# A change to a kernel

A Trainium2 kernel in raw Bass. Each change is traced through the code before it is run; then its result is given, and at the end why.

## The inputs

From the reference program:

~~~python
kernel_name = 'mk_recurrent_d2_jaxref_r8_7eb036'
~~~

The reference program's inputs, by name, type and shape:

~~~text
L0_attn_x: float32 [32, 256, 128]
L0_attn_Wq: float32 [128, 128]
L0_attn_Wk: float32 [128, 128]
L0_attn_Wv: float32 [128, 128]
L0_attn_Wo: float32 [128, 128]
L0_ffn_centroids: float32 [8, 128]
L0_ffn_ln_g: float32 [8, 128]
L0_ffn_ln_b: float32 [8, 128]
L0_ffn_W1: float32 [8, 128, 512]
L0_ffn_b1: float32 [8, 512]
L0_ffn_W2: float32 [8, 512, 128]
L0_ffn_b2: float32 [8, 128]
L1_attn_w_r: float32 [128, 128]
L1_attn_w_k: float32 [128, 128]
L1_attn_w_v: float32 [128, 128]
L1_attn_w_g: float32 [128, 128]
L1_attn_w_o: float32 [128, 128]
L1_attn_time_maa_k: float32 [128]
L1_attn_time_maa_v: float32 [128]
L1_attn_time_maa_r: float32 [128]
L1_attn_time_maa_g: float32 [128]
L1_attn_time_decay: float32 [16]
L1_attn_time_faaaa: float32 [16]
L1_attn_ln_g: float32 [128]
L1_attn_ln_b: float32 [128]
L1_ffn_gate_w: float32 [128, 8]
L1_ffn_gate_b: float32 [8]
L1_ffn_w1: float32 [8, 128, 512]
L1_ffn_b1: float32 [8, 512]
L1_ffn_w2: float32 [8, 512, 128]
L1_ffn_b2: float32 [8, 128]
~~~

## The kernel

This version passes the check below. Parts that the changes do not touch are left out, as marked.

~~~python
from collections import namedtuple
from contextlib import ExitStack
import concourse.bass as bass
from concourse import mybir
ALU = mybir.AluOpType
ACT = mybir.ActivationFunctionType
F32 = mybir.dt.float32
I32 = mybir.dt.int32
U32 = mybir.dt.uint32
AX = mybir.AxisListType
P = 128
B, L, D = 32, 256, 128
TOK = B * L
NT = TOK // P
GT = 4
G = NT // GT
GW = GT * P
E, F = 8, 512
FC = F // P
HEADS, HN = 16, 8
SLOT = 256
HALVES = SLOT // P
CHOICES = (1, 2)
TILES = tuple(TOK * c // SLOT + E - 1 for c in CHOICES)
MAXT = max(TILES)
THR = TOK // SLOT
ROW = D + 2
NO_TOKEN = 2 * TOK
FILL = 16
FILLS = tuple(-(-t * SLOT // (P * FILL)) for t in TILES)
YB = 4
DVE_TILES = 2
PT, PAIRS = 2 * GT, G // 2
GOT_BEFORE = (16 * PAIRS // 2,) * 2 + (0,) * 2
CHOSEN_EARLY = NT - 2 * PT
LN_EPS = 1e-5
DEN_EPS = 1e-6
GN_EPS = 1e-5 * 64
HUGE = 3.0e38
ENGINES = 5
WB = 4
COL_PARAMS = 16 * 11
PARAMS = 16 * 12
LOADS_BEFORE = ((0,) * WB, tuple((TILES[0] + WB - 1 - q) // WB for q in range(WB)))
CREDIT = 2
WORDS = 11012
C_B1 = (0, E * FC)
C_LNG = 2 * E * FC
C_LNB = C_LNG + E
C_CENT = C_LNB + E
C_MAA = C_CENT + E
C_GNG = C_MAA + 4
C_GNB = C_GNG + 1
class Steps:
    def __init__(self, sem, per=0):
        self.sem, self.per, self.base, self.n = sem, per, 0, 0
    def at(self, i):
        assert self.n in (0, self.per), (self.n, self.per)
        self.base, self.n = i * self.per, 0
    def one(self):
        self.n += 1
        return 1
    def all(self):
        return self.base + self.n
def program(nc, a, out):
    with ExitStack() as ctx:
        def sb(name, shape, dt=F32):
            return ctx.enter_context(nc.sbuf_tensor(name, shape, dt))
        def sem(name):
            return ctx.enter_context(nc.semaphore(name))
        X = sb("X", [P, NT, D])
        XN = sb("XN", [P, NT, D])
        S = sb("S", [P, NT, D])
        XN2 = sb("XN2", [P, NT, D])
        KV = [XN2[:, par * NT // 2:(par + 1) * NT // 2, :].rearrange("p a b -> p (a b)") for par in range(2)]
        TOEP = sb("TOEP", [P, HEADS, 2 * P])
        COLS = sb("COLS", [P, P])
        IDENT = sb("IDENT", [P, P])
        UPPER = sb("UPPER", [P, P])
        ONES = sb("ONES", [P, P])
        BLOCK = sb("BLOCK", [P, D + HEADS])
        ZERO4 = sb("ZERO4", [P, 1])
        EPSC = sb("EPSC", [P, 3])
        IE8 = sb("IE8", [P, E])
        ITHR = sb("ITHR", [P, THR])
        ITILE = sb("ITILE", [P, MAXT])
        TAG = sb("TAG", [P, NT, 2])
        DST = sb("DST", [P, WB, HALVES], U32)
        TD = sb("TD", [P, HEADS])
        TU = sb("TU", [P, HEADS])
        LW = sb("LW", [P, HEADS])
        GB = sb("GB", [P, E])
        GWT = sb("GWT", [P, E])
        WA = sb("WA", [P, 4, D])
        WT = sb("WT", [P, 5, D])
        B2 = sb("B2", [P, E, D])
        MX = sb("MX", [P, 2, NT])
        IDX = sb("IDX", [P, NT])
        CNT = sb("CNT", [P, 4, E])
        TE = sb("TE", [P, MAXT], I32)
        TEF = sb("TEF", [P, MAXT])
        POSF = sb("POSF", [P, NT])
        POS = sb("POS", [P, 2, NT], U32)
        WTS = sb("WTS", [P, 3, NT])
        ARENA = sb("ARENA", [P, WORDS])
        def carve(space=None, begin=0):
            space = ARENA if space is None else space
            at, words = [begin], space.shape[-1]
            def take(*shape):
                n = 1
                for s in shape:
                    n *= s
                v = space[:, at[0]:at[0] + n]
                at[0] += n
                assert at[0] <= words, at[0]
                if len(shape) == 2:
                    v = v.rearrange("p (a b) -> p a b", a=shape[0])
                if len(shape) == 3:
                    v = v.rearrange("p (a b c) -> p a b c", a=shape[0], b=shape[1])
                return v
            return take
        PS = ctx.enter_context(nc.psum_tensor("PS", [P, 8, 512], F32))
        disp = [nc.dram_tensor(f"disp{la}", (FILLS[la] * P * FILL, ROW), F32, kind="Internal").ap() for la in range(2)]
        ybuf = nc.dram_tensor("ybuf", (3 * TOK + P * FILL, D), F32, kind="Internal").ap()
        x_dram = a["L0_attn_x"].rearrange("b (h p) d -> p (b h) d", p=P)
        out_dram = out.rearrange("b (h p) d -> p (b h) d", p=P)
        phase_done = sem("phase_done")
        passed = sem("passed")
        td_in = sem("td_in")
        cols_in = sem("cols_in")
        params_in = sem("params_in")
        wt_turned = sem("wt_turned")
        b2_in = sem("b2_in")
        rows_zeroed = sem("rows_zeroed")
        consts_made = sem("consts_made")
        pool_steps = sem("pool_steps")
        cols_turned = sem("cols_turned")
        cols_kept = sem("cols_kept")
        zero_filled = sem("zero_filled")
        ranks_kept = sem("ranks_kept")
        slots_made = sem("slots_made")
        lw_made = sem("lw_made")
        exp_made = sem("exp_made")
        toep_cut = sem("toep_cut")
        x_in = [sem(f"x_in{i}") for i in range(2)]
        out_done = sem("out_done")
        def some(layer, names):
            names = names.split()
            return namedtuple("Sems", names)(*(sem(f"{n}_{layer}") for n in names))
        LNS = [some(la, "ln_steps var_made sd_made rs_made xn_made xn_kept xn_turned xt_made logits_made lg_kept")
               for la in range(2)]
        w1_made = sem("w1_made")
        xp_made = sem("xp_made")
        nb_made, xn2_kept = sem("nb_made"), sem("xn2_kept")
        RT = [some(la, "rt_steps onehot_made ranks_made w_exp") for la in range(2)]
        SC = [some(la, "staged0 staged1 slots_staged sent0 sent1") for la in range(2)]
        w_in = [sem(f"w_in{q}") for q in range(WB)]
        rows_in = [sem(f"rows_in{q}") for q in range(WB)]
        got = [sem(f"got{q}") for q in range(YB)]
        FF = [some(la, "turned xf_made h_made "
                       "hid_made y_made dst_steps b2_made par_made y_kept y_out0 y_out1") for la in range(2)]
        CB = [some(la, "u_steps u_made silu_made post_steps x_made") for la in range(2)]
        AT = some("a0", "xs_in0 xs_in1 turned xt_made qkv_made ek_made eq_made v_made phi_steps phi_made "
                        "aug_made masked num_made out_steps out_made o_turned ot_kept s_made s_kept")
        RW = some("a1", "xs_in0 xs_in1 turned xt_made mix_steps mixed kv_proj r_proj g_made k_kept v_kept r_kept "
                        "g_kept kv_made chunk_steps prod_made red_made gn_steps sq_in sq_made "
                        "sd_in sd_made yn_made yt_made ya_made yg_made s_made s_kept pad_zeroed")
        def rounds(eng, first, count, body, ways=2, turns=1):
            with eng.Fori(0, count // (ways * turns)) as it:
                for u in range(ways * turns):
                    q = (first + u) % ways
                    body(it * (ways * turns) + (first + u), q, it * turns + (first + u) // ways)
        def tile_rounds(eng, first, end, body):
            start = first
            while start < WB or (end - start) % WB:
                body(start, start % WB, start // WB)
                start += 1
            rounds(eng, start, end - start, body, WB)
        def hold(eng, s, value):
            eng.wait_ge(s, value)
            eng.sem_inc(passed, 1)
        def barrier(eng, n):
            eng.drain().then_inc(phase_done, 1)
            eng.wait_ge(phase_done, ENGINES * n)
        def row(arr, g, j):
            return arr[:, bass.ds(g * GT + j, 1), :].rearrange("p a d -> p (a d)")
        def grp(arr, g):
            return arr[:, bass.ds(g * GT, GT), :]
        t1 = carve()
        XN_ST = [t1(GT, D) for _ in range(2)]
        XT_ST = [t1(GT, P) for _ in range(2)]
        ST = [t1(2 * GT, 6) for _ in range(2)]
        SM = [t1(9, 2 * GT) for _ in range(2)]
        X_COLS, N_COLS, BOTH_COLS = slice(0, GT), slice(GT, 2 * GT), slice(0, 2 * GT)
        EMPTY = S[:].rearrange("p a d -> p (a d)")[:, 0:FILL * ROW]
        ROWS = t1(P)
        WNAT = t1(5, D)
        EXPO = S[:].rearrange("p a d -> p (a d)")[:, 24 * D:26 * D]
        t2 = carve(S[:].rearrange("p a d -> p (a d)"), NT * D // 2 - 512)
        LG = t2(NT, E)
        RA, RB, RC, RD = [t2(NT, E) for _ in range(4)]
        RTH = t2(E, THR)
        RTT = t2(MAXT, E)
        RONE = t2(NT)
        OH = [t2(NT, E) for _ in range(2)]
        t3 = carve()
        A_XS = [t3(GT, D) for _ in range(2)]
        A_XT = [t3(GT, P) for _ in range(2)]
        A_E = t3(GT, P)
        A_E2 = t3(GT, P)
        A_KF = [t3(GT, D) for _ in range(2)]
        A_VA = [t3(GT, D + HEADS) for _ in range(2)]
        A_QF = [t3(GW) for _ in range(2)]
        A_M = t3(2, D + HEADS)
        A_DD = t3(GT, HEADS)
        A_O = t3(GT, D)
        A_OT = t3(GW)
        A_ND = PS[:, 5:7, :].rearrange("p b (j c) -> p (b j) c", j=2)
        A_NUM, A_DEN = A_ND[:, :, 0:D], A_ND[:, :, D:D + HEADS]
        t4 = carve()
        F_W1 = [t4(F) for _ in range(WB)]
        F_W2 = [t4(FC, D) for _ in range(WB)]
        F_D = [t4(HALVES, ROW) for _ in range(WB)]
        F_C = [t4(HALVES) for _ in range(2)]
        F_X = [t4(SLOT) for _ in range(2)]
        F_H = [t4(FC, SLOT) for _ in range(2)]
        F_Y = [t4(HALVES, D) for _ in range(2)]
        F_PAR = [t4(FC + 2) for _ in range(2)]
        F_B2 = [t4(D) for _ in range(2)]
        t7 = carve()
        M_Y = [t7(PT, D) for _ in range(2)]
        M_W = [t7(PT, D) for _ in range(2)]
        M_N = [t7(PT, D) for _ in range(2)]
        M_T = [t7(PT, P) for _ in range(2)]
        M_ST = [t7(PT, 6) for _ in range(2)]
        M_SM = [t7(8, PT) for _ in range(2)]
        t5 = carve()
        C_Y = [t5(2 * GT, D) for _ in range(YB)]
        C_U = [t5(GT, D) for _ in range(2)]
        C_S = [t5(GT, D) for _ in range(2)]
        C_T = [t5(GT, D) for _ in range(2)]
        t6 = carve()
        R_XS = [t6(GT, D) for _ in range(2)]
        R_XT = [t6(2, L + 1) for _ in range(2)]
        R_MIX = t6(4, GW)
        R_K, R_V = [t6(GW) for _ in range(2)]
        R_R = [t6(GW) for _ in range(2)]
        R_G = [t6(GW) for _ in range(2)]
        R_P = [t6(1024), B2[:].rearrange("p e d -> p (e d)")]
        R_Y = [t6(GW) for _ in range(2)]
        R_YC = t6(GW)
        R_SQ = t6(GW)
        R_YN = t6(GT, D)
        R_XX = R_YN.rearrange("p a b -> p (a b)")
        R_YA = R_YC
        R_YG = WA[:].rearrange("p a d -> p (a d)")
        R_SM = t6(4, 64)
        STAGE = [sb(f"STAGE{i}", [P, GT, ROW]) for i in range(2)]
        POS_ST = [sb(f"POS_ST{i}", [P, 2, GT], U32) for i in range(2)]
        def load_b2(sp, la):
            src = a[f"L{la}_ffn_b2"].rearrange("(o e) d -> o (e d)", o=1).to_broadcast([P, E * D])
            sp.dma_start(B2[:].rearrange("p e d -> p (e d)"), src).then_inc(b2_in, 16)
        def sp_attention_loads(sp, la, dst, sems, turned, src, ahead):
            sc = SC[la]
            n = 16 * GT * CHOICES[la]
            def load(i, par, use):
                hold(sp, turned, i + 1)
                sp.dma_start(dst[par], grp(XN, i)).then_inc(sems[par], 16)
            def stage(g, par, use, first=False):
                if not first:
                    hold(sp, (sc.sent0, sc.sent1)[par], n * use)
                sp.dma_start(STAGE[par][:, :, 0:D], grp(src, g)).then_inc((sc.staged0, sc.staged1)[par], 16)
            def both(g, par, use):
                load(g + ahead, (par + ahead) % 2, use)
                stage(g, par, use)
            for i in range(ahead):
                load(i, i % 2, 0)
            for g in range(2):
                load(g + ahead, (g + ahead) % 2, 0)
                stage(g, g, 0, True)
            rounds(sp, 2, G - 2 - ahead, both)
            for g in range(G - ahead, G):
                stage(g, g % 2, g // 2)
# ... lines 284 to 334 left out
            def store(t, q, use):
                hold(pool, f.y_kept, t + CREDIT + 1)
                for h in range(HALVES):
                    pool.indirect_dma_start(
                        out=ybuf, out_offset=bass.IndirectOffsetOnAxis(ap=DST[:, q, h:h + 1], axis=0),
                        in_=F_Y[q % 2][:, h, :], in_offset=None).then_inc((f.y_out0, f.y_out1)[q % 2], 16)
# ... lines 341 to 343 left out
        def weight(i, g):
            return WTS[:, i, bass.ds(g * GT, GT)].unsqueeze(2).to_broadcast([P, GT, D])
        def pool_combine(pool):
            def second_choice(g, q, use):
                hold(pool, got[q], GOT_BEFORE[q] + 16 * CHOICES[1] * (use + 1))
                y = C_Y[q][:, GT:2 * GT, :]
                pool.tensor_tensor(y, y, weight(1, g), ALU.mult).then_inc(w1_made, 1)
            def result(g, par):
                hold(pool, CB[1].post_steps, g + 1)
                pool.tensor_tensor(grp(X, g), C_T[par], grp(X, g), ALU.add).then_inc(CB[1].x_made, 1)
            def body(g, q, use):
                second_choice(g, q, use)
                result(g - 2, q % 2)
# ... lines 357 to 371 left out
            def store(g):
                hold(sp, CB[1].x_made, g + CREDIT + 1)
                sp.dma_start(out_dram[:, bass.ds(g * GT, GT), :], grp(X, g)).then_inc(out_done, 16)
            def body(g, q, use):
                fetch(g, q, use)
                store(g - YB - 1)
# ... lines 378 to 386 left out
        def sp_fetch_pairs(sp):
            rows = ybuf[0:TOK, :].rearrange("(n p) d -> p n d", p=P)
            def fetch(i, par, use, first=False):
                if not first:
                    hold(sp, CB[0].silu_made, i - 1)
                sp.dma_start(M_Y[par], rows[:, bass.ds(i * PT, PT), :]).then_inc(got[par], 16)
            for i in range(2):
                fetch(i, i, 0, True)
            rounds(sp, 2, PAIRS - 2, fetch)
        def pair(arr, i):
            return arr[:, bass.ds(i * PT, PT), :]
# ... lines 398 to 412 left out
            def add(i, par, use):
                hold(pool, got[par], 16 * (use + 1))
                pool.tensor_tensor(M_Y[par], M_Y[par], pair(XN, i), ALU.add).then_inc(CB[0].u_made, 1)
            def result(i, par):
                hold(pool, CB[0].post_steps, i + 1)
                pool.tensor_tensor(pair(X, i), pair(X, i), M_W[par], ALU.add).then_inc(CB[0].x_made, 1)
            def body(i, par, use):
                result(i - 1, 1 - par)
                add(i + 2, par, use + 1)
# ... lines 422 to 451 left out
            def body(i, par, use):
                turn(i, par)
                logits(i - 1, 1 - par)
# ... lines 455 to 458 left out
        def pe_ranks(pe, la):
            r = RT[la]
            pe.wait_ge(r.onehot_made, 1)
            oh = RA.rearrange("p t e -> p (t e)")
            pe.matmul(PS[:, 4, :], UPPER[:], oh, start=True, stop=True)
            pe.matmul(PS[:, 5, :], ONES[:], oh, start=True, stop=True).then_inc(r.ranks_made, 1)
# ... lines 465 to 468 left out
            def turn(g, par, use):
                pe.wait_ge(xs_in[par], 16 * (use + 1))
                pe.wait_ge(AT.xt_made, g)
                for j in range(GT):
                    last = pe.transpose(PS[:, 0, j * P:(j + 1) * P], A_XS[par][:, j, :], IDENT[:])
                last.then_inc(AT.turned, 1)
# ... lines 475 to 499 left out
            def turn_back(g):
                pe.wait_ge(AT.out_made, g + 1)
                pe.wait_ge(AT.s_kept, g)
                for j in range(GT):
                    last = pe.transpose(PS[:, 7, j * P:(j + 1) * P], A_O[:, j, :], IDENT[:])
                last.then_inc(AT.o_turned, 1)
            def final(g):
                pe.wait_ge(AT.ot_kept, g + 1)
                for j in range(GT):
                    last = pe.matmul(PS[:, 7, j * D:(j + 1) * D], A_OT[:, j * P:(j + 1) * P], WA[:, 3, :],
                                     start=True, stop=True)
                last.then_inc(AT.s_made, 1)
            def body(g, par, use, first=False, left=2):
                if left > 0:
                    project(g + 1, 1 - par)
                if first:
                    pe.wait_ge(ranks_kept, 1)
                sums(g, par)
                if not first:
                    turn_back(g - 1)
                if left > 1:
                    turn(g + 2, par, use + 1)
                apply(g, par)
                if not first:
                    final(g - 1)
# ... lines 525 to 566 left out
            def body(t, q, use):
                turn(t + 1, (q + 1) % WB, use + (q + 1) // WB)
                hidden(t, q, use)
                result(t - 1, (q - 1) % WB, use + (q - 1) // WB)
# ... lines 571 to 601 left out
            def project_g(g):
                pe.wait_ge(RW.xt_made, g + 2 if not isinstance(g, int) or g + 2 <= G else G)
                pe.matmul(PS[:, 0, :], WT[:, 3, :], R_MIX[:, 3, :], start=True, stop=True).then_inc(RW.g_made, 1)
# ... lines 605 to 616 left out
            def turn_back(g):
                pe.wait_ge(RW.yn_made, g + 1)
                pe.wait_ge(RW.k_kept, g + 3 if not isinstance(g, int) or g + 3 <= G else G)
                for j in range(GT):
                    last = pe.transpose(PS[:, 1, j * P:(j + 1) * P], R_YN[:, j, :], IDENT[:])
                last.then_inc(RW.yt_made, 1)
# ... lines 623 to 629 left out
            def body(g, par, use, has=(1, 1, 1, 1)):
                chunk(g, par, 0)
                chunk(g, par, 1)
                if has[2] and has[1]:
                    project_kvr(g + 1, not has[0])
                chunk(g, par, 2)
                if has[0]:
                    final(g - 2)
                if has[3]:
                    turn(g + 2, par, use + 1)
                chunk(g, par, 3)
                if has[2]:
                    project_g(g + 1)
                if has[1]:
                    turn_back(g - 1)
# ... lines 645 to 649 left out
            pe.wait_ge(ranks_kept, 2)
            project_kvr(1, True)
            all_groups(pe, body)
            final(G - 2)
            turn_back(G - 1)
            final(G - 1)
        def all_groups(eng, body):
            body(0, 0, 0, (0, 0, 1, 1))
            body(1, 1, 0, (0, 1, 1, 1))
            rounds(eng, 2, G - 4, body, turns=2)
            body(G - 2, (G - 2) % 2, (G - 2) // 2, (1, 1, 1, 0))
            body(G - 1, (G - 1) % 2, (G - 1) // 2, (1, 1, 0, 0))
        def act_norm(act):
            s = LNS[0]
            act.sem_inc(s.xn_kept, CREDIT)
            act.sem_inc(s.xt_made, CREDIT)
            act.sem_inc(xn2_kept, CREDIT)
            def root(i, par, cols):
                act.wait_ge(s.var_made, i + 1)
                nc.scalar.activation(SM[par][:, 6, cols], SM[par][:, 5, cols], ACT.Sqrt).then_inc(s.sd_made, 1)
            def keep(i, par, use):
                hold(act, s.xn_made, i + 1)
                hold(act, xp_made, 2 * i + 2)
                nc.scalar.activation(grp(XN, use + par * (G // 2)), XN_ST[par], ACT.Copy).then_inc(s.xn_kept, 1)
                act.wait_ge(s.xn_turned, i + CREDIT + 1)
                act.wait_ge(s.logits_made, i + 1)
                nc.scalar.activation(XT_ST[par].rearrange("p a b -> p (a b)"), PS[:, par, :], ACT.Copy
                                     ).then_inc(s.xt_made, 1)
            def second(i, par, use):
                act.wait_ge(nb_made, i - 1)
                for j in range(GT):
                    last = nc.scalar.activation(
                        row(XN2, use - 1 + par * (G // 2), j), row(XN, use - 1 + par * (G // 2), j), ACT.Identity,
                        bias=SM[par][:, 8, GT + j:GT + j + 1], scale=SM[par][:, 7, GT + j:GT + j + 1])
                last.then_inc(xn2_kept, 1)
            def body(i, par, use):
                root(i, par, BOTH_COLS)
                second(i - 1, 1 - par, use + par - 1)
                keep(i - 1, 1 - par, use + par - 1)
            root(0, 0, X_COLS)
            act.wait_ge(cols_turned, 1)
            nc.scalar.activation(COLS[:], PS[:, 0, 0:P], ACT.Copy).then_inc(cols_kept, 1)
            root(1, 1, X_COLS)
            keep(0, 0, 0)
            root(2, 0, BOTH_COLS)
            keep(1, 1, 0)
            rounds(act, 3, G - 4, body, turns=2)
            body(G - 1, 1, G // 2 - 1)
            root(G, 0, N_COLS)
            second(G - 1, 1, G // 2 - 1)
            keep(G - 1, 1, G // 2 - 1)
            root(G + 1, 1, N_COLS)
            second(G, 0, G // 2)
            second(G + 1, 1, G // 2)
        def act_merge(act):
            b, s = CB[0], LNS[1]
            act.sem_inc(b.x_made, CREDIT)
            act.sem_inc(s.xn_kept, CREDIT)
            act.sem_inc(s.xt_made, CREDIT)
            def silu(i, par):
                act.wait_ge(b.u_made, i + 1)
                act.wait_ge(b.x_made, i + 1)
                nc.scalar.activation(M_W[par], M_Y[par], ACT.Silu).then_inc(b.silu_made, 1)
            def root(i, par):
                act.wait_ge(s.var_made, i + 1)
                nc.scalar.activation(M_SM[par][:, 6, :], M_SM[par][:, 5, :], ACT.Sqrt).then_inc(s.sd_made, 1)
            def keep(i, par):
                hold(act, s.xn_made, i + 1)
                nc.scalar.activation(pair(XN, i), M_N[par], ACT.Copy).then_inc(s.xn_kept, 1)
                act.wait_ge(s.xn_turned, i + CREDIT + 1)
                act.wait_ge(s.logits_made, i + 1)
                nc.scalar.activation(M_T[par].rearrange("p (b a) c -> p b (a c)", b=2),
                                     PS[:, 2 * par:2 * par + 2, :], ACT.Copy).then_inc(s.xt_made, 1)
            def body(i, par, use):
                silu(i + 1, 1 - par)
                keep(i - 3, 1 - par)
                root(i - 1, 1 - par)
            silu(0, 0)
            silu(1, 1)
            for i in (1, 2):
                silu(i + 1, (i + 1) % 2)
                root(i - 1, (i - 1) % 2)
            rounds(act, 3, PAIRS - 4, body)
            keep(PAIRS - 4, 0)
            root(PAIRS - 2, 0)
            keep(PAIRS - 3, 1)
            root(PAIRS - 1, 1)
            keep(PAIRS - 2, 0)
            keep(PAIRS - 1, 1)
        def act_linear_attention(act):
            def keep_turned(g, par):
                act.wait_ge(AT.turned, g + CREDIT + 1)
                nc.scalar.activation(A_XT[par].rearrange("p a b -> p (a b)"), PS[:, 0, :], ACT.Copy
                                     ).then_inc(AT.xt_made, 1)
            def exps(g, par):
                act.wait_ge(AT.qkv_made, g + 1)
                kv = PS[:, 2:4, :].rearrange("p b (j c d) -> p (b j) c d", c=2, d=D)
                nc.scalar.activation(A_E, kv[:, :, 0, :], ACT.Exp).then_inc(AT.ek_made, 1)
                nc.scalar.activation(A_VA[par][:, :, 0:D], kv[:, :, 1, :], ACT.Copy).then_inc(AT.v_made, 1)
                nc.scalar.activation(A_E2.rearrange("p a b -> p (a b)"), PS[:, 1, :], ACT.Exp
                                     ).then_inc(AT.eq_made, 1)
            def keep_out(g):
                act.wait_ge(AT.o_turned, g + 1)
                nc.scalar.activation(A_OT, PS[:, 7, :], ACT.Copy).then_inc(AT.ot_kept, 1)
            def keep_s(g):
                hold(act, AT.s_made, g + CREDIT + 1)
                nc.scalar.activation(grp(S, g), PS[:, 7, :].rearrange("p (a d) -> p a d", d=D), ACT.Copy
                                     ).then_inc(AT.s_kept, 1)
            def body(g, par, use, first=False, left=2):
                if left > 0:
                    exps(g + 1, 1 - par)
                if not first:
                    keep_out(g - 1)
                if left > 1:
                    keep_turned(g + 2, par)
                if not first:
                    keep_s(g - 1)
            def decays(heads):
                act.wait_ge(lw_made, 2)
                for h in heads:
                    nc.scalar.activation(TOEP[:, h, :], EXPO, ACT.Exp, scale=LW[:, h:h + 1]).then_inc(exp_made, 1)
            keep_turned(0, 0)
            exps(0, 0)
            keep_turned(1, 1)
            decays(range(12))
            body(0, 0, 0, first=True)
            decays(range(12, HEADS))
            body(1, 1, 0)
            rounds(act, 2, G - 4, body, turns=2)
            body(G - 2, 0, G // 2 - 1, left=1)
            body(G - 1, 1, G // 2 - 1, left=0)
            keep_out(G - 1)
            keep_s(G - 1)
        def act_experts(act, la, func):
            f = FF[la]
            act.sem_inc(f.hid_made, CREDIT)
            def body(t, q, use):
                par = q % 2
                act.wait_ge(f.h_made, t + CREDIT + 1)
                act.wait_ge(f.par_made, t + 1)
                act.wait_ge(f.y_made, t + 1)
                for c in range(FC):
                    last = nc.scalar.activation(
                        F_H[par][:, c, :], PS[:, 2 + 2 * par + c // 2, (c % 2) * SLOT:(c % 2 + 1) * SLOT],
                        func, bias=F_PAR[par][:, c:c + 1])
                last.then_inc(f.hid_made, 1)
            tile_rounds(act, 0, TILES[la], body)
        def act_combine(act):
            b = CB[1]
            def body(g, par, use):
                act.wait_ge(b.u_made, g + 1)
                act.wait_ge(b.x_made, g + 1)
                nc.scalar.activation(C_S[par], C_U[par], ACT.Silu).then_inc(b.silu_made, 1)
            rounds(act, 0, G, body)
        def act_recurrence(act):
            def keep_turned(g, par):
                act.wait_ge(RW.turned, g + CREDIT + 1)
                nc.scalar.activation(R_XT[par][:, :, 1:L + 1], PS[:, 0, :].rearrange("p (s t) -> p s t", s=2),
                                     ACT.Copy).then_inc(RW.xt_made, 1)
            def keep_kvr(g, par):
                act.wait_ge(RW.kv_proj, g + 1)
                act.wait_ge(RW.kv_made, g)
                for ps, dst, s in ((1, R_K, RW.k_kept), (2, R_V, RW.v_kept), (3, R_R[par], RW.r_kept)):
                    if ps == 3:
                        act.wait_ge(RW.r_proj, g + 1)
                    nc.scalar.activation(dst.rearrange("p (h t n) -> p t h n", t=GT, n=HN),
                                         PS[:, ps, :].rearrange("p (t h n) -> p t h n", t=GT, n=HN),
                                         ACT.Copy).then_inc(s, 1)
            def gates(g, par, first=False):
                act.wait_ge(RW.g_made, g + 1)
                if not first:
                    act.wait_ge(RW.yg_made, g - 1)
                nc.scalar.activation(R_G[par], PS[:, 0, :], ACT.Silu).then_inc(RW.g_kept, 1)
            def squares(g):
                act.wait_ge(RW.sq_in, g + 1)
                nc.scalar.activation(R_SQ, R_YC, ACT.Square).then_inc(RW.sq_made, 1)
            def roots(g):
                act.wait_ge(RW.sd_in, g + 1)
                nc.scalar.activation(R_SM[:, 2, :], R_SM[:, 1, :], ACT.Sqrt, scale=1.0 / HN,
                                     bias=EPSC[:, 2:3]).then_inc(RW.sd_made, 1)
            def affine(g):
                act.wait_ge(RW.yt_made, g + 1)
                nc.scalar.activation(R_YA, PS[:, 1, :], ACT.Identity, scale=COLS[:, C_GNG:C_GNG + 1],
                                     bias=COLS[:, C_GNB:C_GNB + 1]).then_inc(RW.ya_made, 1)
            def keep_s(g):
                hold(act, RW.s_made, g + 1)
                nc.scalar.activation(grp(S, g), PS[:, 2, :].rearrange("p (a d) -> p a d", d=D), ACT.Copy
                                     ).then_inc(RW.s_kept, 1)
            def body(g, par, use, has=(1, 1, 1, 1)):
                if has[2]:
                    keep_kvr(g + 1, 1 - par)
                if has[1]:
                    squares(g - 1)
                    roots(g - 1)
                if has[0]:
                    keep_s(g - 2)
                if has[3]:
                    keep_turned(g + 2, par)
                if has[1]:
                    affine(g - 1)
                if has[2]:
                    gates(g + 1, 1 - par, not has[1])
            act.sem_inc(RW.s_kept, CREDIT)
            keep_turned(0, 0)
            keep_turned(1, 1)
            act.wait_ge(RT[1].w_exp, 1)
            nc.scalar.activation(WTS[:, 2, :], WTS[:, 2, :], ACT.Exp).then_inc(RT[1].w_exp, 1)
            keep_kvr(0, 0)
            gates(0, 0, True)
            all_groups(act, body)
            keep_s(G - 2)
            squares(G - 1)
            roots(G - 1)
            affine(G - 1)
            keep_s(G - 1)
        def variance_stages(v, s, k, st, sm):
            def sums():
                v.wait_ge(s.ln_steps, k.all())
                v.tensor_tensor(sm[:, 0, :], st[:, :, 1], st[:, :, 4], ALU.add).then_inc(s.ln_steps, k.one())
                v.tensor_tensor(sm[:, 1, :], st[:, :, 1], st[:, :, 4], ALU.subtract)
                v.tensor_tensor(sm[:, 2, :], st[:, :, 2], st[:, :, 5], ALU.add).then_inc(s.ln_steps, k.one())
            def squares():
                v.wait_ge(s.ln_steps, k.all())
                v.scalar_tensor_tensor(out=sm[:, 3, :], in0=sm[:, 1, :], scalar=D / 4.0, in1=sm[:, 1, :],
                                       op0=ALU.mult, op1=ALU.mult).then_inc(s.ln_steps, k.one())
                v.tensor_scalar(sm[:, 0, :], sm[:, 0, :], 0.5, None, ALU.mult).then_inc(s.ln_steps, k.one())
            def both():
                v.wait_ge(s.ln_steps, k.all())
                v.tensor_tensor(sm[:, 4, :], sm[:, 2, :], sm[:, 3, :], ALU.add).then_inc(s.ln_steps, k.one())
            def variance():
                v.wait_ge(s.ln_steps, k.all())
                v.tensor_scalar(sm[:, 5, :], sm[:, 4, :], 1.0 / D, LN_EPS, ALU.mult, ALU.add
                                ).then_inc(s.var_made, 1)
            return sums, squares, both, variance
        def dve_norm(v):
            s = LNS[0]
            k = Steps(s.ln_steps, 6)
            v.sem_inc(s.lg_kept, CREDIT)
            def moments(i, par, use, cols):
                k.at(i)
                if not (isinstance(i, int) and i < 2):
                    hold(v, s.xn_made, i - 1)
                    hold(v, xp_made, 2 * i - 2)
                if cols.start == 0:
                    v.wait_ge(x_in[par], 16 * (use + 1))
                    for j in range(GT):
                        last = v.bn_stats(ST[par][:, j, :], row(X, use + par * (G // 2), j))
                if cols.stop == 2 * GT:
                    for j in range(GT):
                        last = v.bn_stats(ST[par][:, GT + j, :], XN_ST[par][:, j, :])
                last.then_inc(s.ln_steps, k.one())
            def inverses(i, par, cols):
                if not (isinstance(i, int) and i < 2):
                    hold(v, xn2_kept, CREDIT + i - 3)
                v.wait_ge(s.sd_made, i + 1)
                v.reciprocal(SM[par][:, 7, cols], SM[par][:, 6, cols]).then_inc(s.rs_made, 1)
            def second_bias(i, par):
                hold(v, s.rs_made, i + 1)
                v.scalar_tensor_tensor(out=SM[par][:, 8, N_COLS], in0=SM[par][:, 0, N_COLS], scalar=-1.0,
                                       in1=SM[par][:, 7, N_COLS], op0=ALU.mult, op1=ALU.mult
                                       ).then_inc(nb_made, 1)
# ... lines 911 to 935 left out
            def logits(i, par, use):
                hold(v, s.logits_made, i + CREDIT + 1)
                v.tensor_copy(grp(LG, use + par * (G // 2)),
                              PS[:, 4 + par, 0:GT * E].rearrange("p (t e) -> p t e", e=E)).then_inc(s.lg_kept, 1)
            def body(i, par, use):
                step((i, par, use, BOTH_COLS), (i - 1, 1 - par, use + par - 1, BOTH_COLS))
                logits(i - 3, 1 - par, use + par - 2)
# ... lines 943 to 957 left out
            def gated(i, par):
                hold(v, b.silu_made, i + 1)
                v.tensor_tensor(M_W[par], M_W[par], pair(S, i), ALU.mult).then_inc(b.post_steps, 1)
# ... lines 961 to 968 left out
            def inverses(i, par):
                v.wait_ge(s.sd_made, i + 1)
                v.reciprocal(M_SM[par][:, 7, :], M_SM[par][:, 6, :]).then_inc(s.rs_made, 1)
# ... lines 972 to 980 left out
            def logits(i, par):
                hold(v, s.logits_made, i + CREDIT + 1)
                v.tensor_tensor(pair(LG, i), PS[:, 4 + par, 0:PT * E].rearrange("p (t e) -> p t e", e=E),
                                GB[:].unsqueeze(1).to_broadcast([P, PT, E]), ALU.add).then_inc(s.lg_kept, 1)
            def body(i, par, use, has=(1, 1, 1, 1)):
                other = 1 - par
                stages = (None,) * 4
                if has[0]:
                    gated(i, par)
                if has[1]:
                    moments(i - 1, other)
                    stages = variance_stages(v, s, k, M_ST[other], M_SM[other])
                if has[2]:
                    inverses(i - 2, par)
                for j in range(4):
                    if stages[j]:
                        stages[j]()
                    if has[2]:
                        apply(i - 2, par, 2 * j)
                        apply(i - 2, par, 2 * j + 1)
                if has[3]:
                    logits(i - 4, par)
# ... lines 1003 to 1016 left out
            def step(ins):
                ins.then_inc(r.rt_steps, k.one())
                v.wait_ge(r.rt_steps, k.all())
# ... lines 1020 to 1043 left out
            def weights():
                v.wait_ge(r.w_exp, 2)
                step(v.tensor_scalar(WTS[:, 0, :], WTS[:, 2, :], 1.0, None, ALU.add))
                step(v.reciprocal(WTS[:, 0, :], WTS[:, 0, :]))
                step(v.tensor_tensor(WTS[:, 1, :], WTS[:, 2, :], WTS[:, 0, :], ALU.mult))
            def keep_ranks():
                v.wait_ge(r.ranks_made, 1)
                v.tensor_copy(RD.rearrange("p t e -> p (t e)"), PS[:, 4, :])
                ins = v.tensor_copy(RB.rearrange("p t e -> p (t e)"), PS[:, 5, :])
                ins.then_inc(ranks_kept, 1)
                v.wait_ge(ranks_kept, la + 1)
            def running_totals():
                for e in range(E):
                    last = v.tensor_tensor_scan(RC[:, :, e], RONE, RB[:, :, e], 0.0, ALU.mult, ALU.add)
                step(last)
# ... lines 1059 to 1077 left out
            def tiles():
                step(v.tensor_tensor(RTT, ITILE[:].unsqueeze(2).to_broadcast([P, MAXT, E]),
                                     CNT[:, 2, :].unsqueeze(1).to_broadcast([P, MAXT, E]), ALU.is_ge))
                step(v.tensor_reduce(TEF[:], RTT, AX.X, ALU.add))
                step(v.tensor_scalar(TEF[:], TEF[:], float(E - 1), None, ALU.min))
                step(v.tensor_copy(TE[:], TEF[:]))
# ... lines 1084 to 1105 left out
            def mask(g):
                v.wait_ge(AT.aug_made, g + 1)
                v.tensor_tensor(A_M, PS[:, 4, :].rearrange("p (s c) -> p s c", s=2)[:, :, 0:D + HEADS],
                                BLOCK[:].unsqueeze(1).to_broadcast([P, 2, D + HEADS]), ALU.mult
                                ).then_inc(AT.masked, 1)
# ... lines 1111 to 1121 left out
            def body(g, par, use, final_group=False):
                mask(g)
                if not final_group:
                    phi(g + 1, 1 - par)
                divide(g)
# ... lines 1127 to 1203 left out
            def body(t, q, use):
                e = inputs(t + 1, (q + 1) % WB, use + (q + 1) // WB)
                result(t - 1, (q - 1) % WB, use + (q - 1) // WB)
                out_bias(e, t + 1, (q + 1) % 2)
# ... lines 1208 to 1223 left out
            def total(g, q):
                v.wait_ge(b.u_steps, ku.all())
                v.wait_ge(w1_made, g + 1)
                v.tensor_tensor(C_U[q % 2], C_U[q % 2], C_Y[q][:, GT:2 * GT, :], ALU.add).then_inc(b.u_made, 1)
            def gated(g, par):
                hold(v, b.silu_made, g + 1)
                if not (isinstance(g, int) and g < 2):
                    hold(v, b.x_made, CREDIT + g - 1)
                v.tensor_tensor(C_T[par], C_S[par], grp(S, g), ALU.mult).then_inc(b.post_steps, 1)
            def body(g, q, use, first=False, final_group=False):
                if not final_group:
                    first_choice(g, q, use)
                if not first:
                    gated(g - 1, (q - 1) % 2)
                if not final_group:
                    total(g, q)
# ... lines 1240 to 1252 left out
            def differences(g, par):
                v.wait_ge(RW.xt_made, g + 1)
                v.wait_ge(RW.mixed, g)
                v.tensor_tensor(R_XX.rearrange("p (s t) -> p s t", s=2), R_XT[par][:, :, 0:L],
                                R_XT[par][:, :, 1:L + 1], ALU.subtract).then_inc(RW.mix_steps, 1)
# ... lines 1258 to 1266 left out
            def products(g, par, c):
                v.wait_ge(RW.chunk_steps, 4 * g + c + 1)
                if c == 0:
                    v.wait_ge(RW.r_kept, g + 1)
                if not (isinstance(g, int) and 4 * g + c < 2):
                    v.wait_ge(RW.red_made, 4 * g + c - 1)
                prod = R_P[c % 2].rearrange("p (a n m) -> p a n m", n=HN, m=HN)
                ps = PS[:, 4 + 2 * (c % 2):6 + 2 * (c % 2), :].rearrange("p b (a n m) -> p (b a) n m", n=HN, m=HN)
                r = R_R[par][:, c * P:(c + 1) * P].rearrange("p (a n) -> p a n", n=HN)
                v.tensor_tensor(prod, ps, r.unsqueeze(3).to_broadcast([P, HEADS, HN, HN]), ALU.mult
                                ).then_inc(RW.prod_made, 1)
            def total(g, par, c):
                v.wait_ge(RW.prod_made, 4 * g + c + 1 + CREDIT)
                v.tensor_reduce(R_Y[par][:, c * P:(c + 1) * P].rearrange("p (a m) -> p a m", m=HN),
                                R_P[c % 2].rearrange("p (a n m) -> p a m n", n=HN, m=HN), AX.X, ALU.add
                                ).then_inc(RW.red_made, 1)
            def means(g, par):
                kc.at(g)
                v.wait_ge(RW.red_made, 4 * g + 4)
                v.tensor_reduce(R_SM[:, 0, :], R_Y[par].rearrange("p (a m) -> p a m", m=HN), AX.X, ALU.add
                                ).then_inc(RW.gn_steps, kc.one())
            def center(g, par):
                v.wait_ge(RW.gn_steps, kc.all())
                v.wait_ge(RW.yg_made, g)
                v.scalar_tensor_tensor(out=R_YC.rearrange("p (a m) -> p a m", m=HN),
                                       in0=R_SM[:, 0, :].unsqueeze(2).to_broadcast([P, 64, HN]),
                                       scalar=-1.0 / HN, in1=R_Y[par].rearrange("p (a m) -> p a m", m=HN),
                                       op0=ALU.mult, op1=ALU.add).then_inc(RW.sq_in, 1)
            def sum_squares(g):
                v.wait_ge(RW.sq_made, g + 1)
                v.tensor_reduce(R_SM[:, 1, :], R_SQ.rearrange("p (a m) -> p a m", m=HN), AX.X, ALU.add
                                ).then_inc(RW.sd_in, 1)
            def inverses(g):
                v.wait_ge(RW.sd_made, g + 1)
                v.reciprocal(R_SM[:, 3, :], R_SM[:, 2, :]).then_inc(RW.gn_steps, kc.one())
            def normalize(g):
                v.wait_ge(RW.gn_steps, kc.all())
                v.tensor_tensor(R_YN.rearrange("p t (h m) -> p h t m", m=HN),
                                R_YC.rearrange("p (h t m) -> p h t m", t=GT, m=HN),
                                R_SM[:, 3, :].rearrange("p (h t) -> p h t", t=GT).unsqueeze(3)
                                .to_broadcast([P, HEADS, GT, HN]), ALU.mult).then_inc(RW.yn_made, 1)
            def gate(g, par):
                v.wait_ge(RW.ya_made, g + 1)
                v.wait_ge(RW.g_kept, g + 1)
                v.wait_ge(RW.s_made, g)
                v.tensor_tensor(R_YG, R_YA, R_G[par], ALU.mult).then_inc(RW.yg_made, 1)
            def body(g, par, use, has=(1, 1, 1, 1)):
                before, other = has[1], 1 - par
                if has[2] and before:
                    mixes(g + 1, other)
                if before:
                    means(g - 1, other)
                products(g, par, 0)
                if before:
                    center(g - 1, other)
                total(g, par, 0)
                products(g, par, 1)
                if before:
                    sum_squares(g - 1)
                total(g, par, 1)
                products(g, par, 2)
                if before:
                    inverses(g - 1)
                total(g, par, 2)
                if before:
                    normalize(g - 1)
                products(g, par, 3)
                total(g, par, 3)
                if before:
                    gate(g - 1, other)
                if has[3]:
                    differences(g + 2, par)
            choose, chosen, weights, keep_ranks, running_totals, begins, slots, tiles = route
            choose(CHOSEN_EARLY, NT - CHOSEN_EARLY)
            chosen()
            differences(0, 0)
            mixes(0, 0)
            differences(1, 1)
            weights()
            keep_ranks()
            mixes(1, 1)
            running_totals()
            begins()
            slots()
            tiles()
            all_groups(v, body)
            means(G - 1, (G - 1) % 2)
            center(G - 1, (G - 1) % 2)
            sum_squares(G - 1)
            inverses(G - 1)
            normalize(G - 1)
            gate(G - 1, (G - 1) % 2)
        block = ctx.enter_context(nc.Block())
        @block.sync
        def _(sp):
            row = lambda n: a[n].rearrange("(o d) -> o d", o=1)
            sp.dma_start(TD[:], row("L1_attn_time_decay").to_broadcast([P, HEADS])).then_inc(td_in, 16)
            for par in range(2):
                g = par * (G // 2)
                sp.dma_start(grp(X, g), x_dram[:, g * GT:(g + 1) * GT, :]).then_inc(x_in[par], 16)
            sp.wait_ge(rows_zeroed, 1)
            for c, n, r in ((C_B1[0], "L0_ffn_b1", E * FC), (C_B1[1], "L1_ffn_b1", E * FC)):
                sp.dma_start(ROWS[c:c + r, :], a[n].rearrange("e (c f) -> (e c) f", f=P)).then_inc(cols_in, 16)
            for c, n in ((C_LNG, "L0_ffn_ln_g"), (C_LNB, "L0_ffn_ln_b"), (C_CENT, "L0_ffn_centroids")):
                sp.dma_start(ROWS[c:c + E, :], a[n]).then_inc(cols_in, 16)
            for c, n in ((C_MAA, "time_maa_k"), (C_MAA + 1, "time_maa_v"), (C_MAA + 2, "time_maa_r"),
                         (C_MAA + 3, "time_maa_g"), (C_GNG, "ln_g"), (C_GNB, "ln_b")):
                sp.dma_start(ROWS[c:c + 1, :], row("L1_attn_" + n)).then_inc(cols_in, 16)
            def load_x(i, par, use):
                sp.wait_ge(x_in[par], 16 * use)
                g = use + par * (G // 2)
                sp.dma_start(grp(X, g), x_dram[:, bass.ds(g * GT, GT), :]).then_inc(x_in[par], 16)
            rounds(sp, 2, G - 2, load_x)
            for i, n in enumerate(("w_k", "w_v", "w_r", "w_g", "w_o")):
                sp.dma_start(WNAT[:, i, :], a["L1_attn_" + n]).then_inc(params_in, 16)
            for i, n in enumerate(("Wq", "Wk", "Wv", "Wo")):
                sp.dma_start(WA[:, i, :], a["L0_attn_" + n]).then_inc(params_in, 16)
            sp.dma_start(GWT[:], a["L1_ffn_gate_w"]).then_inc(params_in, 16)
            sp.dma_start(GB[:], row("L1_ffn_gate_b").to_broadcast([P, E])).then_inc(params_in, 16)
            sp.dma_start(TU[:], row("L1_attn_time_faaaa").to_broadcast([P, HEADS])).then_inc(params_in, 16)
            load_b2(sp, 0)
            sp.wait_ge(rows_zeroed, 3)
            for la in range(2):
                fill = disp[la].rearrange("(c p r) d -> c p (r d)", p=P, r=FILL)
                for c in range(FILLS[la]):
                    sp.dma_start(fill[c], EMPTY).then_inc(zero_filled, 16)
            sp.wait_ge(zero_filled, 16 * sum(FILLS))
            barrier(sp, 1)
            sp_attention_loads(sp, 0, A_XS, (AT.xs_in0, AT.xs_in1), AT.turned, XN2, 4)
            barrier(sp, 2)
            sp_experts(sp, 0)
            barrier(sp, 3)
            sp_fetch_pairs(sp)
            barrier(sp, 4)
            sp_attention_loads(sp, 1, R_XS, (RW.xs_in0, RW.xs_in1), RW.turned, XN, 2)
            barrier(sp, 5)
            load_b2(sp, 1)
            sp_experts(sp, 1)
            barrier(sp, 6)
            sp_fetch_y(sp)
        @block.gpsimd
        def _(pool):
            k = Steps(pool_steps)
            def made(ins):
                ins.then_inc(pool_steps, k.one())
                pool.wait_ge(pool_steps, k.all())
            made(pool.memset(ONES[:], 1.0))
            made(pool.affine_select(out=IDENT[:], in_=ONES[:], compare_op=ALU.is_equal, fill=0.0, base=0,
                                    pattern=[[1, P]], channel_multiplier=-1))
            made(pool.affine_select(out=UPPER[:], in_=ONES[:], compare_op=ALU.is_gt, fill=0.0, base=0,
                                    pattern=[[1, P]], channel_multiplier=-1))
            bv = BLOCK[:, 0:D].rearrange("p (h n) -> p h n", n=HN)
            ov = ONES[:].rearrange("p (h n) -> p h n", n=HN)
            made(pool.affine_select(out=bv, in_=ov, compare_op=ALU.is_ge, fill=0.0, base=0,
                                    pattern=[[-HN, HEADS], [0, HN]], channel_multiplier=1))
            made(pool.affine_select(out=bv, in_=bv, compare_op=ALU.is_ge, fill=0.0, base=HN - 1,
                                    pattern=[[HN, HEADS], [0, HN]], channel_multiplier=-1))
            made(pool.affine_select(out=BLOCK[:, D:D + HEADS], in_=ONES[:, 0:HEADS], compare_op=ALU.is_ge, fill=0.0,
                                    base=0, pattern=[[-HN, HEADS]], channel_multiplier=1))
            made(pool.affine_select(out=BLOCK[:, D:D + HEADS], in_=BLOCK[:, D:D + HEADS], compare_op=ALU.is_ge,
                                    fill=0.0, base=HN - 1, pattern=[[HN, HEADS]], channel_multiplier=-1))
            made(pool.iota(IE8[:], [[1, E]], base=-E, channel_multiplier=0, allow_small_or_imprecise_dtypes=True))
            made(pool.iota(ITHR[:], [[SLOT, THR]], base=0, channel_multiplier=0,
                           allow_small_or_imprecise_dtypes=True))
            made(pool.iota(ITILE[:], [[1, MAXT]], base=0, channel_multiplier=0,
                           allow_small_or_imprecise_dtypes=True))
            made(pool.iota(EXPO, [[1, 2 * P]], base=-1, channel_multiplier=-1,
                           allow_small_or_imprecise_dtypes=True))
            made(pool.affine_select(out=EXPO, in_=EXPO, compare_op=ALU.is_ge, fill=0.0, base=-1,
                                    pattern=[[1, 2 * P]], channel_multiplier=-1))
            made(pool.iota(TAG[:, :, 0], [[P, NT]], base=0, channel_multiplier=1,
                           allow_small_or_imprecise_dtypes=True))
            pool.wait_ge(rows_zeroed, 2)
            pool.iota(EMPTY.rearrange("p (r w) -> p r w", w=ROW)[:, :, D], [[1, FILL]], base=NO_TOKEN,
                      channel_multiplier=FILL, allow_small_or_imprecise_dtypes=True).then_inc(rows_zeroed, 1)
            for i, eps in enumerate((LN_EPS, DEN_EPS, GN_EPS)):
                made(pool.memset(EPSC[:, i:i + 1], eps))
            pool.memset(ZERO4[:], 0.0).then_inc(consts_made, 1)
            pool_norm(pool)
            barrier(pool, 1)
            pool.wait_ge(exp_made, HEADS)
            for h in range(HEADS):
                d = TOEP[:, h, 0:P]
                pool.affine_select(out=d, in_=d, compare_op=ALU.is_ge, fill=0.0, base=-1,
                                   pattern=[[1, P]], channel_multiplier=-1).then_inc(toep_cut, 1)
            pool_send(pool, 0, None)
            barrier(pool, 2)
            pool_store_y(pool, 0)
            barrier(pool, 3)
            pool_merge(pool)
            barrier(pool, 4)
            def kv_products(g, par):
                hold(pool, RW.v_kept, g + 1)
                if not (isinstance(g, int) and g < 2):
                    hold(pool, RW.chunk_steps, 4 * g - 4)
                pool.tensor_tensor(
                    KV[par].rearrange("p (a n m) -> p a n m", n=HN, m=HN),
                    R_K.rearrange("p (a n) -> p a n", n=HN).unsqueeze(3).to_broadcast([P, 64, HN, HN]),
                    R_V.rearrange("p (a m) -> p a m", m=HN).unsqueeze(2).to_broadcast([P, 64, HN, HN]),
                    ALU.mult).then_inc(RW.kv_made, 1)
            pool_send(pool, 1, kv_products)
            barrier(pool, 5)
            pool_store_y(pool, 1)
            barrier(pool, 6)
            pool_combine(pool)
        @block.tensor
        def _(pe):
            pe.wait_ge(consts_made, 1)
            pe.wait_ge(cols_in, COL_PARAMS)
            pe.transpose(PS[:, 0, 0:P], ROWS, IDENT[:]).then_inc(cols_turned, 1)
            pe.wait_ge(cols_kept, 1)
            pe_norm(pe, 0)
            pe.wait_ge(params_in, PARAMS)
            for i in range(5):
                last = pe.transpose(PS[:, 6 + i // 4, i % 4 * P:(i % 4 + 1) * P], WNAT[:, i, :], IDENT[:])
            last.then_inc(wt_turned, 1)
            barrier(pe, 1)
            pe_linear_attention(pe)
            barrier(pe, 2)
            pe_experts(pe, 0)
            barrier(pe, 3)
            pe_norm(pe, 1)
            barrier(pe, 4)
            pe_recurrence(pe)
            barrier(pe, 5)
            pe_experts(pe, 1)
            barrier(pe, 6)
        @block.scalar
        def _(act):
            act.wait_ge(td_in, 16)
            nc.scalar.activation(LW[:], TD[:], ACT.Exp).then_inc(lw_made, 1)
            act_norm(act)
            act.wait_ge(wt_turned, 1)
            wt = WT[:].rearrange("p a b -> p (a b)")
            nc.scalar.activation(wt[:, 0:GW], PS[:, 6, :], ACT.Copy)
            nc.scalar.activation(wt[:, GW:5 * D], PS[:, 7, 0:D], ACT.Copy)
            barrier(act, 1)
            act_linear_attention(act)
            barrier(act, 2)
            act_experts(act, 0, ACT.Relu)
            barrier(act, 3)
            act_merge(act)
            barrier(act, 4)
            act_recurrence(act)
            barrier(act, 5)
            act_experts(act, 1, ACT.Gelu)
            barrier(act, 6)
            act_combine(act)
        @block.vector
        def _(v):
            v.memset(ROWS, 0.0).then_inc(rows_zeroed, 1)
            v.memset(EMPTY, 0.0).then_inc(rows_zeroed, 1)
            v.wait_ge(lw_made, 1)
            v.tensor_scalar(LW[:], LW[:], 1.0e4, -1.0, ALU.min, ALU.mult).then_inc(lw_made, 1)
# ... lines 1521 to 1534 left out
_INS = ['L0_attn_x', 'L0_attn_Wq', 'L0_attn_Wk', 'L0_attn_Wv', 'L0_attn_Wo', 'L0_ffn_centroids', 'L0_ffn_ln_g',
# ... lines 1536 to 1539 left out
def kernel(**inputs):
# ... lines 1541 to 1546 left out
    for name in _INS:
        arr = _np.ascontiguousarray(inputs[name])
        arrays[f"in_{name}"] = arr
        args[name] = nc.dram_tensor(f"in_{name}", arr.shape, _mybir.dt.from_np(arr.dtype), kind="ExternalInput").ap()
    out = nc.dram_tensor("out_0", (B, L, D), _mybir.dt.float32, kind="ExternalOutput").ap()
# ... lines 1552 to 1555 left out
~~~

## The check

Each version is built for the chip and then run in the instruction-level simulator with its race detector on. The run must end, and the outputs must be finite and agree with the reference within bounds. A version can fail by a data race, a semaphore race, a deadlock, NaN or inf, wrong values, a read of memory that it has not written, or a refusal by the build. The simulator fills memory that was never written with NaN and refuses most reads of bytes that still belong to an earlier tile.

## Change 1, to the kernel above

~~~diff
--- before.py
+++ after.py
@@ -136,7 +136,7 @@
         pool_steps = sem("pool_steps")
         cols_turned = sem("cols_turned")
         cols_kept = sem("cols_kept")
-        zero_filled = sem("zero_filled")
+        zero_filled = [sem(f"zero_filled{i}") for i in range(2)]
         ranks_kept = sem("ranks_kept")
         slots_made = sem("slots_made")
         lw_made = sem("lw_made")
@@ -772,6 +772,7 @@
             exps(0, 0)
             keep_turned(1, 1)
             decays(range(12))
+            act.wait_ge(zero_filled[1], 16 * FILLS[1])
             body(0, 0, 0, first=True)
             decays(range(12, HEADS))
             body(1, 1, 0)
@@ -1389,8 +1390,8 @@
             for la in range(2):
                 fill = disp[la].rearrange("(c p r) d -> c p (r d)", p=P, r=FILL)
                 for c in range(FILLS[la]):
-                    sp.dma_start(fill[c], EMPTY).then_inc(zero_filled, 16)
-            sp.wait_ge(zero_filled, 16 * sum(FILLS))
+                    sp.dma_start(fill[c], EMPTY).then_inc(zero_filled[la], 16)
+            sp.wait_ge(zero_filled[0], 16 * FILLS[0])
             barrier(sp, 1)
             sp_attention_loads(sp, 0, A_XS, (AT.xs_in0, AT.xs_in1), AT.turned, XN2, 4)
             barrier(sp, 2)
~~~

### Trace

1. The hunks, in the diff's order.
   - Hunk 1 turns `zero_filled` from one semaphore into a list of two, `zero_filled0` and `zero_filled1`.
   - Hunk 2 adds `act.wait_ge(zero_filled[1], 16 * FILLS[1])` in `act_linear_attention`, between `decays(range(12))` and `body(0, 0, 0, first=True)`.
   - Hunk 3 makes each fill of `disp[la]` increment `zero_filled[la]`. SP now waits only for `zero_filled[0]` at `16 * FILLS[0]` before `barrier(sp, 1)`. The DMA source is still `EMPTY`, the first words of `S`.

2. Counts. TILES = (8192/256 + 7, 16384/256 + 7) = (39, 71). One fill covers 128 * 16 = 2048 rows. FILLS = (ceil(9984/2048), ceil(18176/2048)) = (5, 9). `zero_filled[0]` ends at 80 and SP waits for 80. `zero_filled[1]` ends at 144 and ACT waits for 144. Each wait asks for the full total of its own semaphore, so no subset of completions can meet it. The Trainium skill's page on DMA says engines post their increments independently and only the full count means landed. The old shared count of 224 had the same property. Splitting matters here: with one shared semaphore a wait for 80 could be met by mixed fills, and the list prevents that.

3. Does the source `EMPTY` stay intact while the nine `disp[1]` fills are in flight past barrier 1? `EMPTY` is `S` words 0 to 16 * 130 = 2080, i.e. rows 0 to 16.25, touching groups 0 to 4. The ACT writer is `keep_s(g)`, which writes `grp(S, g)`. Trips by hand: `body(0, first=True)` runs `exps(1)` and `keep_turned(2)`, with no `keep_s`. `body(1)` runs `keep_s(0)`, the first write, to words 0 to 512. A middle trip, `body(5)`, writes group 4, words 2048 to 2560, the last overlap with `EMPTY`. The final `keep_s(15)` is far beyond. All of these follow the new wait in ACT's stream, so all nine reads have finished before word 0 is overwritten.

4. Do other engines write those words in the second phase? Router scratch `t2` begins at 64 * 128 / 2 - 512 = 3584, above 2080. `EXPO` is words 3072 to 3328, written by Pool before barrier 1 and read by `decays`. `decays(range(12, HEADS))` still comes after `body(0)` and before `body(1)`, unchanged. The attention tiles `A_*` come from `ARENA`, except `A_ND`, `A_NUM` and `A_DEN`, which are views of `PS`. SP's `stage` reads `XN2` into `STAGE`. No printed line other than `keep_s` touches `S[0:2080]` there; parts of `dve_linear_attention`, `pool_send` and `dve_route` are left out.

5. Is the destination ordered? `disp[0]` receives tokens by `pool_send(pool, 0, None)` after barrier 1, and SP has passed 80 before its barrier increment, so those fills are ordered. `disp[1]` belongs to `pool_send(pool, 1, kv_products)`, after barrier 4. Chain: fill completion, ACT's wait for 144, ACT's `drain().then_inc(phase_done, 1)` at barrier 2, Pool's `wait_ge(phase_done, ENGINES * n)`. Both the scatter and layer 1's expert reads lie beyond it.

6. Can the new wait hang? SP issues all fourteen fills before its wait for 80 and before barrier 1. Besides SP's own earlier `x_in` waits in `load_x`, they depend only on `rows_zeroed` reaching 3, from two DVE memsets and the Pool iota. ACT is past barrier 1 when it waits, so SP has already issued the fills, and nothing in them waits on ACT. PE and DVE stalled behind ACT cannot hold a DMA back.

7. Neighbours on ACT: the preceding `decays` activations increment `exp_made`, which reaches 12; the last four follow `body(0)`, whose `exps(1)` needs `qkv_made` from PE. Pool waits for `exp_made` at 16 and is merely delayed. PE's `body(0)` waits for `ranks_kept` from DVE and, in `turn(2, 0, 1)`, for an `A_XS` load that SP issues behind the fills; no fill waits on PE.

8. Resources and names. One more semaphore brings the printed list to about 156. Every printed use of `zero_filled` is indexed; a use in left-out lines cannot be seen. `FILLS` is a module constant visible in `act_linear_attention`.

9. Weighing. No printed place gives a fault. The riskiest new access is the late read of `EMPTY` by the `disp[1]` fills against `keep_s(0)`, and it is closed by `act.wait_ge(zero_filled[1], 16 * FILLS[1])`. The later scatter into `disp[1]` is closed by barrier 2 after that same wait. The forecast is a pass, with the left-out uses of `S` and `zero_filled` as the remaining doubt.

Verdict before the run: it passes the check (chance of passing: 92 in 100).

### Result

The version passed the check.

## Why change 1 passed

A near version failed with a semaphore race:

~~~text
SemaphoreRace: SP (I-137) waits for semaphore $112 zero_filled >= 80, which can be met by SP (I-122) (incremented it to 16), SP (I-123) (incremented it to 32), SP (I-124) (incremented it to 48), SP (I-125) (incremented it to 64), SP (I-126) (incremented it to 80) and also by SP (I-131) (incremented it to 160), SP (I-132) (incremented it to 176), SP (I-133) (incremented it to 192), SP (I-134) (incremented it to 208), SP (I-135) (incremented it to 224): on hardware the wait may pass after either.
~~~

From that version to this one:

~~~diff
--- before.py
+++ after.py
@@ -137,5 +137,5 @@
         cols_turned = sem("cols_turned")
         cols_kept = sem("cols_kept")
-        zero_filled = sem("zero_filled")
+        zero_filled = [sem(f"zero_filled{i}") for i in range(2)]
         ranks_kept = sem("ranks_kept")
         slots_made = sem("slots_made")
@@ -773,5 +773,5 @@
             keep_turned(1, 1)
             decays(range(12))
-            act.wait_ge(zero_filled, 16 * sum(FILLS))
+            act.wait_ge(zero_filled[1], 16 * FILLS[1])
             body(0, 0, 0, first=True)
             decays(range(12, HEADS))
@@ -1391,6 +1391,6 @@
                 fill = disp[la].rearrange("(c p r) d -> c p (r d)", p=P, r=FILL)
                 for c in range(FILLS[la]):
-                    sp.dma_start(fill[c], EMPTY).then_inc(zero_filled, 16)
-            sp.wait_ge(zero_filled, 16 * FILLS[0])
+                    sp.dma_start(fill[c], EMPTY).then_inc(zero_filled[la], 16)
+            sp.wait_ge(zero_filled[0], 16 * FILLS[0])
             barrier(sp, 1)
             sp_attention_loads(sp, 0, A_XS, (AT.xs_in0, AT.xs_in1), AT.turned, XN2, 4)
~~~

The place most easily broken is the wait that lets SP into `barrier(sp, 1)` while the nine `disp[1]` fills may still be in flight. The near version kept one semaphore and waited for `16 * FILLS[0]` = 80. Its message says that wait "can be met by" SP (I-122) to (I-126), the first five increments listed, "and also by" (I-131) to (I-135), which reach 224. Five increments from either set make 80, so the wait does not show that the `disp[0]` fills landed. The DMA page supplies the rule: completion is not FIFO per issuing engine, and two DMAs in flight on one semaphore can fill each other's count.

Here `.then_inc(zero_filled[la], 16)` gives each layer its own semaphore. `zero_filled[0]` receives exactly five increments and SP waits for all 80; `zero_filled[1]` receives nine and ACT waits for all 144.

The other risk is the source. `EMPTY` is `S` words 0 to 2079, and `keep_s(0)` overwrites its start. `act.wait_ge(zero_filled[1], 16 * FILLS[1])` stands before `body(0, 0, 0, first=True)`, and `keep_s(0)` runs only in `body(1, 1, 0)`. ACT's barrier 2 then carries the completion to Pool's layer 1 scatter.

On a chip. No chip run of this version is shown, and a pass in the simulator leaves that open.

The trace in hindsight. The forecast was right. Step 2 decided it: each wait asks for the full total of its own semaphore, and a shared count of 80 "could be met by mixed fills", which is the near version's message. Recounting gives 39 and 71 tiles, 5 and 9 fills, waits of 80 and 144, and a 2080-word `EMPTY` reaching into group 4, as steps 2 and 3 say. Step 4 leaned on the printed lines alone for other writers of `S[0:2080]`, with `dve_linear_attention`, `pool_send` and `dve_route` partly left out; step 8 did so for unseen uses of `zero_filled`. The pass settles both for the simulator.

To carry over. When a wait for a group of DMAs is cut down to some of them, check that every increment of its semaphore that the wait does not count is ordered after the wait or after the increments it counts, and that the transfers left in flight have a full-count wait before a compute engine overwrites their source.
